# A change to a kernel

A Trainium2 kernel in raw Bass. Each change is traced through the code before it is run; then its result is given, and at the end why.

## The inputs

The reference program's inputs, by name, type and shape:

~~~text
x: float32 [32, 256, 128]
adj: float32 [32, 256, 256]
L0_gnn_w_se: float32 [3, 128]
L0_gnn_b_se: float32 [3]
L0_gnn_conv1_w: float32 [128, 128, 1]
L0_gnn_bn1_g: float32 [128]
L0_gnn_bn1_b: float32 [128]
L0_gnn_bn1_m: float32 [128]
L0_gnn_bn1_v: float32 [128]
L0_gnn_conv2_w: float32 [128, 128, 17]
L0_gnn_bn2_g: float32 [128]
L0_gnn_bn2_b: float32 [128]
L0_gnn_bn2_m: float32 [128]
L0_gnn_bn2_v: float32 [128]
L0_gnn_w_msg: float32 [128, 128]
L0_gnn_b_msg: float32 [128]
L0_gnn_w_ih: float32 [384, 256]
L0_gnn_b_ih: float32 [384]
L0_gnn_w_hh: float32 [384, 128]
L0_gnn_b_hh: float32 [384]
~~~

## The kernel

This version passes the check below. Parts that the changes do not touch are left out, as marked.

~~~python
from contextlib import ExitStack
import numpy as np
import concourse.bass as bass
from concourse import mybir
ALU = mybir.AluOpType
ACT = mybir.ActivationFunctionType
F32 = mybir.dt.float32
F32R = mybir.dt.float32r
P = 128
B = 32
N = 256
TAPS = 17
# ... lines 13 to 16 left out
C = GB * N
# ... lines 18 to 20 left out
JP = PAD // PH
CH = 512
NC = C // CH
MB = N // P
NB = CH // P
TG = TAPS // 4
SL = GB * J
QS = SL // NC
RUN = QS - 4 * JP
KIND = 16
# ... lines 31 to 38 stand in the diff
PRODUCTS = [
    (H3, S0123, True), (D2, S02, True), (D3, S13, False),
    (E1, S01, True), (F0, 0, True), (E3, S23, False),
    (F1, 1, False), (F2, 2, False), (F3, 3, False),
]
NP = len(PRODUCTS)
# ... lines 45 to 57 left out
def build(nc, xt_d, xn_d, adj_d, first_d, wsm_d, wcv_d, idn_d, bmsg_d, out_d):
    with ExitStack() as ctx:
        def sb(name, shape, dt=F32):
            return ctx.enter_context(nc.sbuf_tensor(name, shape, dt))
        def sem(name):
            return ctx.enter_context(nc.semaphore(name))
        x = sb("x", [P, C])
        xr = sb("xr", [P, 4, CH])
        xs, r = xr[:, 0:2, :], xr[:, 2:4, :]
        x_hi, x_lo = sb("x_hi", [P, C], F32R), sb("x_lo", [P, C], F32R)
# ... lines 68 to 74 stand in the diff
        cw_hi = sb("cw_hi", [P, TAPS + NSUM * TG, P], F32R)
        cw_lo = sb("cw_lo", [P, TAPS + NSUM * TG, P], F32R)
        w_hl = sb("w_hl", [P, 2, NW, P], F32R)
        w_hi, w_lo = w_hl[:, 0], w_hl[:, 1]
        first = sb("first", [P, P + MW + NPAR])
        w_first, wm, cst = first[:, 0:P], first[:, P:P + MW], first[:, P + MW:]
        idn = sb("idn", [P, P])
        vec = sb("vec", [P, NVEC])
        bias_rows = sb("bias_rows", [P, MW])
        idn4 = bias_rows[:, 0:P]
        S = sb("S", [P, Q, MB, 4, 4])
        sq3, sq, sqn = sb("sq3", [P, MB * 4, 3]), sb("sq", [P, MB * 4, 1]), sb("sqn", [P, MB * 4, 1])
# ... lines 87 to 96 stand in the diff
        mv = first[:, 96:P].rearrange("p (n s) -> p n s", s=2)
        rstd = mv[:, :, 1]
        shift = mv[:, :, 0].rearrange("p (n s) -> p n s", s=NB)
# ... lines 100 to 105 stand in the diff
        taps = xn
        tapsum = [x[:, i * CH:(i + 1) * CH].rearrange("p (g o) -> p g o", g=TG) for i in range(4)]
# ... lines 108 to 110 left out
        bmsg = z[0:2, 1, P:P + MW]
        w_hhr = z[:, 1, CH - P:CH]
        bank = [ctx.enter_context(nc.psum_tensor(f"bank{i}", [P, CH], F32)) for i in range(8)]
        conv1_bank = bank[0]
        msg_bank = [bank[1], bank[7]]
        lr_bank = [bank[6], bank[5]]
        turn_bank = [bank[6], bank[6], bank[6], bank[1]]
        turn_final_bank = [bank[0], bank[0], bank[1], bank[7]]
        r_bank, z_bank, in_bank, hn_bank = bank[2], bank[3], bank[4], bank[5]
        dist_bank = bank[2:6]
        z_final_bank = [bank[3], bank[2]]
        nmp_bank = bank[1]
        shared_bank, side_bank = bank[6], [bank[7], bank[0]]
# ... lines 124 to 144 left out
        nmp_done, mhi_ready, m_ready = sem("nmp_done"), sem("mhi_ready"), sem("m_ready")
        d_ready, vahi_ready, va_ready = sem("d_ready"), sem("vahi_ready"), sem("va_ready")
        h3hi_ready, h3_ready = sem("h3hi_ready"), sem("h3_ready")
        bn1_ready, idn_loaded, hhr_ready = sem("bn1_ready"), sem("idn_loaded"), sem("hhr_ready")
        elow_ready, ehigh_ready = sem("elow_ready"), sem("ehigh_ready")
# ... lines 150 to 156 stand in the diff
        bias_spread, bias_kept, bias_set = sem("bias_spread"), sem("bias_kept"), sem("bias_set")
        e_ready, ef_ready, vbhi_ready, vb_ready = sem("e_ready"), sem("ef_ready"), sem("vbhi_ready"), sem("vb_ready")
        slot_diff, slot_hi, slot_lo = sem("slot_diff"), sem("slot_hi"), sem("slot_lo")
        conv2_done, copy_ready, p_ready = sem("conv2_done"), sem("copy_ready"), sem("p_ready")
# ... lines 161 to 170 left out
        def chunk(t, k):
            return t[:, k * CH:(k + 1) * CH]
        def nodes(t, b, mb):
            return t[:, b * N + mb * P:b * N + (mb + 1) * P]
        def both_blocks(bank):
            return bank[:, 0:MB * MW].rearrange("p (m c) -> p m c", m=MB)
        def part(t, s, k):
            return t[:, s, k * QS:(k + 1) * QS]
        def early(t, s, n, k):
            return t[:, k * CH + s * QS:k * CH + (s + n) * QS].rearrange("p (s m) -> p s m", s=n)
        def late(t, s, k):
            return t[:, s - F0, k * QS:(k + 1) * QS]
# ... lines 183 to 194 stand in the diff
            return t.rearrange("p (h m b) -> p m h b", h=2, b=2)
# ... lines 196 to 202 stand in the diff
            return H[:, c, :].rearrange("p (k m) -> p k m", k=NC)[:, :, 2 * JP:2 * JP + RUN]
        def grid(t):
            return t.rearrange("p (k m) -> p k m", k=NC)
        def odd_e(k):
            return EF[:, k % 2, 0:4, :].rearrange("p (a two) (m h b) -> p a two m h b", two=2, h=2, b=2)[:, :, 1]
        def odd_nodes(k):
            return odd_e(k)[:, :, :, 1]
        def halved(k):
            return EF[:, k % 2, 0:4, :].rearrange("p (a two) j -> p a two j", two=2)[:, :, 0, :]
        def f32(ap):
            return ap.bitcast(F32)
        @block.sync
        def _(sp):
            def load_x(g, k):
                sp.dma_start(chunk(x, k), xt_d[g, :, k * CH:(k + 1) * CH]).then_inc(x_loaded[k], 16)
            def load_xs(g, k):
                sp.dma_start(xs[:, k % 2], xt_d[g, :, k * CH:(k + 1) * CH]).then_inc(xs_loaded[k % 2], 16)
# ... lines 220 to 222 left out
            def load_adj(g, pair):
                sp.dma_start(adj[:, pair % 2], adj_d[g, pair]).then_inc(adj_loaded[pair % 2], 16)
# ... lines 225 to 228 left out
            def store_last(g):
                def rows(a, b):
                    return out_d[g, :, a:b, :], xn[:, a:b, :]
                sp.wait_ge(out_ready, 4 * g + 1)
                sp.dma_start(*rows(0, NB)).then_inc(out_stored[0], 16)
                for k in (1, 2):
                    sp.wait_ge(act_out_ready, k)
                    sp.dma_start(*rows(NB * k, NB * k + NB)).then_inc(out_stored[k], 16)
                k = NC - 1
                sp.wait_ge(out_ready, 4 * g + 2)
                sp.dma_start(*rows(NB * k, NB * k + 2)).then_inc(out_stored[k], 16)
                sp.wait_ge(out_ready, 4 * g + 3)
                sp.dma_start(*rows(NB * k + 2, NB * k + NB)).then_inc(out_stored[k], 16)
            def load_adj_late(g, pair):
                sp.wait_ge(a_ready, 8 * g + 2 * pair - 2)
# ... lines 244 to 298 left out
        def _(pe):
            def mm(out, lhs, rhs, start=False, stop=False):
                return nc.tensor.matmul(out, lhs, rhs, start=start, stop=stop, skip_group_check=True)
            def three(out, w_h, w_l, v_h, v_l, start, stop):
                mm(out, w_h, v_h, start=start)
                mm(out, w_h, v_l)
                return mm(out, w_l, v_h, stop=stop)
# ... lines 306 to 314 left out
            def spread(bank, cols, start):
                rows = bmsg_r[:, :].rearrange("p (o d) -> p o d", o=1).broadcast_to([P, cols // MW, MW])
                return mm(bank[:, 0:cols].rearrange("p (m c) -> p m c", c=MW), ones_r[:, :], rows, start=start)
            def messages(g, b, first=False):
# ... lines 319 to 324 left out
                bank, k = msg_first_bank[b] if first else msg_bank[b % 2], b // 2
# ... lines 326 to 329 left out
                for mb in range(MB):
                    own = src.rearrange("p (n b) -> p b n", b=2)[:, b % 2, mb * P:(mb + 1) * P]
                    last = mm(out[:, mb], own, wm[:, :], stop=(mb == MB - 1))
                last.then_inc(msg_done, 1)
            def keep_bias():
                pe.wait_ge(msg_ready, 5)
                spread(msg_first_bank[4], MW, True).then_inc(bias_spread, 1)
# ... lines 337 to 346 left out
            def distances(g, q, first=False):
# ... lines 348 to 353 left out
                for mb in range(MB):
                    for i in range(4):
                        rows = slice(32 * i, 32 * i + KIND)
# ... lines 357 to 360 left out
            def gather(g, b, first):
                pair = b // 2
# ... lines 363 to 368 left out
                elif b % 2 == 0:
                    pe.wait_ge(m_ready, 4 * g + pair)
                for mb in range(MB):
                    last = mm(nmp_bank[:, :].rearrange("p (n b) -> p b n", b=2)[:, b % 2], msg[:, b, mb, :],
# ... lines 373 to 382 stand in the diff
                for wh, wl, s in taps:
                    at = HQ * (i >= NTE) + 2 * s
                    vh, vl = (t[:, i, :, at:at + RUN // 2] for t in (T_hi, T_lo))
                    last = three(bank, wh, wl, vh, vl, s == 0, False)
                last.then_inc(third_done, 1)
            def halves(n, extra, bank):
                slot, f = PRODUCTS[n][0:2]
                i = THIRD[slot]
                out = bank[:, :].rearrange("p (x h b) -> p h x b", h=2, b=2)
                for t in range(TG + extra):
                    w = TAPS - 1 if t == TG else (4 * t + f if f < 4 else TAPS + TG * (f - 4) + t)
                    m = t // 2
                    at = (2 * (t % 2) if i >= NTE else 1 + t % 2) * HQ + 2 * m
                    vh, vl = (v[:, i, :, at:at + RUN // 2].rearrange("p k (m b) -> p k m b", b=2) for v in (T_hi, T_lo))
                    last = three(out[:, t % 2].rearrange("p (k m) b -> p k m b", k=NC), cw_hi[:, w, :], cw_lo[:, w, :],
                                 vh, vl, False, t == TG + extra - 1)
                last.then_inc(conv2_done, 1)
            def conv2(g, n, first):
                slot, f, extra = PRODUCTS[n]
                if n == 0:
                    pe.wait_ge(h3_ready, 4 * g + 4)
                elif n == 1:
# ... lines 405 to 407 left out
                elif n == 3:
                    pe.wait_ge(vb_ready, 4 * g)
                if first:
                    pe.wait_ge(cw_ready, n + 1)
# ... lines 412 to 428 stand in the diff
                elif n in SIDES:
                    out = side_bank[SIDES.index(n)]
                else:
                    out = side_bank[PHASES.index(n) % 2]
                for t in range(TG + extra):
                    w = 4 * t if t == TG else (4 * t + f if f < 4 else TAPS + TG * (f - 4) + t)
                    if slot in THIRD:
                        vh, vl = (v[:, THIRD[slot], :, 2 * t:2 * t + RUN] for v in (T_hi, T_lo))
                    else:
                        vh, vl = (whole(v, slot, QS)[:, :, 2 * t:2 * t + RUN]
                                  for v in ((ec_hi, ec_lo) if slot < NE else (V_hi, V_lo)))
                    last = three(out[:, :], cw_hi[:, w, :], cw_lo[:, w, :], vh, vl, n in SHARED and t == 0,
                                 t == TG + extra - 1)
                last.then_inc(conv2_done, 1)
# ... lines 443 to 467 left out
            def mix_stage(g, first):
                for n in (0, 1, 3, 2, 4, 5, 6, 7, 8) if first else range(NP):
# ... lines 470 to 472 left out
                    elif n == 0:
# ... lines 474 to 478 left out
                    elif n == 2:
                        pe.wait_ge(exp_ready, 8 * g + 4)
                        pe.wait_ge(vb_ready, 4 * g)
                        third(g, 0)
# ... lines 483 to 488 stand in the diff
                        if n == 4:
                            pe.wait_ge(pre_ready, 2 * g)
                            distances(g, 1)
                        gather(g, n - 2, first)
# ... lines 493 to 503 stand in the diff
                if k >= 1:
                    pe.wait_ge(r_ready, 4 * g + k)
                part(r_bank, HHR, xk, start=True)
                if k >= 1:
                    pe.wait_ge(hn_ready, 4 * g + k)
                part(hn_bank, HHN, xk, start=True, stop=True)
                if k >= 1:
                    pe.wait_ge(z_ready, 4 * g + k)
                part(z_bank, HHZ, xk, start=True).then_inc(gx_done, 1)
# ... lines 513 to 518 left out
                if k >= 1:
                    part(r_bank, ICR, ck, stop=True).then_inc(rhn_done, 1)
# ... lines 521 to 530 left out
                if k == 0:
                    pe.wait_ge(c_ready, 4 * g + 4)
                    part(r_bank, ICR, ck, stop=True).then_inc(rhn_done, 1)
                part(in_bank, ICN, ck, stop=True).then_inc(in_done, 1)
                if k == 0 and not last:
                    conv1(g + 1, k)
                part(z_bank, ICZ, ck, stop=True).then_inc(z_done, 1)
            def turn(g, k, last):
# ... lines 539 to 541 left out
                elif k in (1, 2):
                    pe.wait_ge(y_ready, 4 * g + k)
                elif k == NC - 1 and not last:
                    pe.wait_ge(msg_ready, 8 * g + 15)
                for j in range(NB):
                    turned = nc.tensor.transpose(turn_bank[k][:, j * P:(j + 1) * P],
                                                 r[:, k % 2, j * P:(j + 1) * P], idn[:, :])
# ... lines 549 to 555 stand in the diff
                part(r_bank, HHR, xk, start=True)
                part(r_bank, IMR, mk)
                pe.wait_ge(hn_ready, 4 * g + k)
                part(hn_bank, HHN, xk, start=True, stop=True)
                part(r_bank, ICR, ck, stop=True).then_inc(rhn_done, 1)
                turn(g, k - 1, True)
                pe.wait_ge(narg_ready, 4 * g + k)
                part(in_bank, IMN, mk, start=True)
                part(in_bank, ICN, ck, stop=True).then_inc(in_done, 1)
                pe.wait_ge(z_ready, 4 * g + k)
                pe.wait_ge(r_ready, 4 * g + k + 1)
# ... lines 567 to 573 stand in the diff
                k = NC - 1
                pe.wait_ge(idn4_ready, 1)
# ... lines 576 to 598 left out
            def warm(out, n, blocks):
                rows = ones_r[:, :].rearrange("p (o d) -> p o d", o=1).broadcast_to([P, blocks, P])
# ... lines 601 to 621 left out
        def _(act):
            def v(c):
                return vec[:, c:c + 1]
            def split_x(g, k, first):
# ... lines 626 to 632 left out
                nc.scalar.activation(chunk(x_hi, k), src, ACT.Copy).then_inc(xhi_ready, 1)
            def relu1(g, k, first=False):
                act.wait_ge(conv1_done, 4 * g + k + 1)
                src = (conv1_first_bank[k] if first else conv1_bank)[:, :].rearrange("p (c m) -> p c m", c=PH)
                dst = H[:, :, k * QS + 2 * JP:k * QS + 2 * JP + RUN]
                nc.scalar.activation(dst, src, ACT.Relu, bias=v(SH1), scale=v(SC1)).then_inc(h_ready, 1)
            def message(g, b, first=False):
# ... lines 640 to 642 left out
                nc.scalar.activation(S[:, b // 4, :, b % 4, :], out[:, :, P:MW], ACT.Copy).then_inc(msg_ready, 1)
            def set_bias(g, b):
# ... lines 645 to 648 left out
                rows = bias_rows[:, :].rearrange("p (o d) -> p o d", o=1).broadcast_to([P, MB, MW])
                nc.scalar.activation(both_blocks(msg_bank[b % 2]), rows, ACT.Copy).then_inc(bias_set, 1)
            def keep_bias():
                act.wait_ge(bias_spread, 1)
                nc.scalar.activation(bias_rows[:, :], msg_first_bank[4][:, 0:MW], ACT.Copy).then_inc(bias_kept, 1)
            def operands(g, q, first=False):
# ... lines 655 to 658 left out
                nc.scalar.activation(LR[:, :, :], src[:, :].rearrange("p (i n) -> p i n", i=2),
                                     ACT.Copy).then_inc(lr_ready, 1)
            def weights(g, b):
                act.wait_ge(dist_done, 8 * g + b + 1)
                if b >= 4:
                    act.wait_ge(nmp_done, 8 * g + b - 3)
# ... lines 665 to 673 stand in the diff
            def d_hi(g, k):
                act.wait_ge(d_ready, 4 * g + k + 1)
                nc.scalar.activation(early(ec_hi, D2, 2, k), EF[:, k % 2, 8:10, :],
                                     ACT.Copy).then_inc(vahi_ready, 1)
            def slot_high(slot, src, done, n):
                act.wait_ge(done, n)
                dst = T_hi[:, THIRD[slot], :, 0:QS] if slot in THIRD else whole(V_hi, slot, QS)
# ... lines 681 to 696 stand in the diff
                if j == 0 and side == 0 and not first:
                    act.wait_ge(msg_ready, 8 * g + 8)
                elif j == 1:
                    act.wait_ge(p_ready, 2 * g + side + 1)
                elif j == 2:
# ... lines 702 to 709 stand in the diff
            def half(g, side, first):
                act.wait_ge(conv2_done, NP * g + (4 if first and side == 1 else SIDES[side] + 1))
                nc.scalar.activation(P1[:, side, :], side_bank[side][:, :], ACT.Identity, bias=v(SH2),
                                     scale=v(SC2)).then_inc(p_ready, 1)
            def relu2(g, c):
                act.wait_ge(t_ready, 4 * g + c + 1)
                nc.scalar.activation(phase(c_hi, c), inner(c), ACT.Relu).then_inc(chi_ready, 1)
# ... lines 717 to 722 left out
            def mix_stage(g, first):
                if first:
                    slot_high(E1, E_all[:, 1], elow_ready, 1)
                    act.wait_ge(hhr_loaded, 16)
                    nc.scalar.activation(w_hi[:, 1, :], w_hhr, ACT.Copy).then_inc(whi_ready, 1)
# ... lines 728 to 734 left out
                    nc.scalar.activation(tw_hi[:, 0:2 * NTE, :], tapsum3, ACT.Copy).then_inc(twhi_ready, 1)
# ... lines 736 to 760 left out
                    shared(g, 2, 1)
# ... lines 762 to 771 left out
                    return
                shared(g, 0, 0)
# ... lines 774 to 790 stand in the diff
                normalise_rows(g - 1, 0)
                normalise_rows(g - 1, 1)
# ... lines 793 to 814 left out
            def gru_stage(g, last):
                for k in range(NC):
# ... lines 817 to 848 left out
                    if final:
                        for h in range(2):
                            half = slice(h * N, (h + 1) * N)
# ... lines 852 to 856 left out
            act.dma_start(xr[:, 0], xt_d[0, :, 0:CH]).then_inc(xs_loaded[0], 16)
            rest = xr[:, 1:4, :].rearrange("p k n -> p (k n)")
            act.dma_start(rest, xt_d[0, :, CH:]).then_inc(xs_loaded[1], 16)
            act.wait_ge(first_loaded, 16)
            nc.scalar.activation(w_hi[:, 0, :], w_first, ACT.Copy).then_inc(whi_ready, 1)
            sums = cw_hi[:, TAPS:, :].rearrange("p (s g) o -> p s g o", g=TG)
            def sum_hi(s):
                nc.scalar.activation(sums[:, s], tapsum[s], ACT.Copy, scale=-1.0 if s == 2 else 1.0).then_inc(cwhi_ready, 1)
            def tap_hi(f):
                dst, src = (t[:, 0:TAPS - 1, :].rearrange("p (g k) o -> p g k o", k=4)[:, :, f] for t in (cw_hi, taps))
# ... lines 867 to 874 stand in the diff
                nc.scalar.activation(w_hi[:, NF:, :], w_rest.rearrange("p (a b) -> p a b", b=P),
                                     ACT.Copy).then_inc(whi_ready, 1)
# ... lines 877 to 885 left out
            nc.scalar.activation(cw_hi[:, TAPS - 1:TAPS, :], last_tap, ACT.Copy).then_inc(cwhi_ready, 1)
# ... lines 887 to 912 left out
        def _(pool):
            def rsqrt(dst, src, eps, n):
                shape = [P, dst.shape[1]]
                nc.gpsimd.tensor_tensor(dst, src, eps.broadcast_to(shape), ALU.add).then_inc(eps_added, 1)
                pool.wait_ge(eps_added, n)
                return nc.gpsimd.tensor_tensor(dst, dst, pconst[:, 2:3].broadcast_to(shape), ALU.pow)
            def pair(t, c):
                return t[:, c:c + 2]
            steps = [0]
            def step(dst, a, b, op):
                nc.gpsimd.tensor_tensor(dst, a, b, op).then_inc(pool_step, 1)
# ... lines 924 to 929 left out
            rsqrt(pair(vec, ISD1), pair(cst, V1), pconst[:, 0:1], 1).then_inc(eps_added, 1)
            pool.wait_ge(eps_added, 2)
            step(pair(vec, SC1), pair(vec, ISD1), pair(cst, G1), ALU.mult)
            step(pair(vec, TM1), pair(vec, SC1), pair(cst, M1), ALU.mult)
            nc.gpsimd.tensor_tensor(pair(vec, SH1), pair(cst, B1), pair(vec, TM1), ALU.subtract).then_inc(bn1_ready, 1)
            pool.wait_ge(bn1_ready, 1)
            half_c = pconst[:, 3:4]
            step(pair(vec, TM1), pair(cst, BIR), pair(cst, BHR), ALU.add)
            step(pair(vec, BR), pair(vec, TM1), half_c.broadcast_to([P, 2]), ALU.mult)
            nc.gpsimd.tensor_tensor(vec[:, BH:BH + 1], cst[:, BHN:BHN + 1], half_c, ALU.mult).then_inc(vec_ready, 1)
            def chunk_rstd(g, k):
                pool.wait_ge(mv_ready, 4 * g + k + 1)
                rsqrt(rstd[:, NB * k:NB * k + NB], mv[:, NB * k:NB * k + NB, 1], pconst[:, 1:2],
# ... lines 943 to 955 stand in the diff
                for k in range(NC):
# ... lines 957 to 962 left out
            for h in range(2):
                pool.wait_ge(eps_ready, h + 1)
                at = NB * (NC - 1) + 2 * h
                last = rstd[:, at:at + 2]
                nc.gpsimd.tensor_tensor(last, last, pconst[:, 2:3].broadcast_to([P, 2]), ALU.pow).then_inc(rstd_ready, 1)
        @block.vector
        def _(dve):
# ... lines 970 to 979 left out
            def setup_small():
                rows = H[:, :, :].rearrange("p c (k m) -> p (c k) m", k=NC)
                nc.vector.memset(f32(ones_r[:, :]), 0.0).then_inc(warm_ready, 1)
                dve.wait_ge(warm_ready, 1)
                nc.vector.memset(f32(ones_r[0:2, :]), 1.0).then_inc(warm_ready, 1)
                nc.vector.memset(rows[:, :, 0:2 * JP], 0.0)
                nc.vector.memset(rows[:, :, 2 * JP + RUN:QS], 0.0).then_inc(warm_ready, 1)
# ... lines 987 to 991 left out
                TT(w_lo[:, 0, :], w_first, f32(w_hi[:, 0, :]), ALU.subtract).then_inc(small_ready, 1)
            def setup_messages():
# ... lines 994 to 996 left out
                STT(bmsg_r[0:2, :], f32(bmsg_r[0:2, :]), con(KNM, 2), bmsg, ALU.mult,
                    ALU.add).then_inc(small_ready, 1)
# ... lines 999 to 1004 left out
            def setup_hhr_lo():
                dve.wait_ge(whi_ready, 2)
                TT(w_lo[:, 1, :], w_hhr, f32(w_hi[:, 1, :]), ALU.subtract).then_inc(hhr_ready, 1)
# ... lines 1008 to 1015 left out
            def setup_third():
                dst = tapsum3.rearrange("p (i s) o -> p i s o", i=NTE)
# ... lines 1018 to 1021 left out
            def setup_third_lo():
                dve.wait_ge(twhi_ready, 1)
                TT(tw_lo[:, 0:2 * NTE, :], tapsum3, f32(tw_hi[:, 0:2 * NTE, :]), ALU.subtract).then_inc(tw_ready, 1)
# ... lines 1025 to 1028 left out
            def setup_tap_lo(f, n):
                dve.wait_ge(cwhi_ready, n)
                dst, src, hi = (t[:, 0:TAPS - 1, :].rearrange("p (g k) o -> p g k o", k=4)[:, :, f]
                                for t in (cw_lo, taps, cw_hi))
                return STT(dst, src, -1.0 if f % 2 else 1.0, f32(hi), ALU.mult, ALU.subtract)
            def split_x(g, k, first):
                dve.wait_ge(xhi_ready, 4 * g + k + 1)
                src = chunk(x, k) if first else xs[:, k % 2]
                TT(chunk(x_lo, k), src, f32(chunk(x_hi, k)), ALU.subtract).then_inc(x_ready, 1)
            def shifted(a, n, q):
                flat = H[:, :, :].rearrange("p a b -> p (a b)")
                at = a * SL + q * QS + 2
                return flat[:, at:at + n * SL].rearrange("p (a b) -> p a b", a=n)[:, :, 0:QS]
            def early_differences(g, k):
                dve.wait_ge(h_ready, 4 * g + k + 1)
                TT(EF[:, k % 2, 8, :], part(H, 2, k), part(H, 3, k), ALU.subtract)
                TT(EF[:, k % 2, 9, :], part(H, 3, k), shifted(0, 1, k)[:, 0], ALU.subtract).then_inc(d_ready, 1)
# ... lines 1046 to 1054 left out
            def slots_e_high():
                flat = H[:, :, :].rearrange("p a b -> p (a b)")
# ... lines 1057 to 1065 left out
            def slot_low(slot, src, n):
                dve.wait_ge(slot_hi, n)
                dst, hi = ((t[:, THIRD[slot], :, 0:QS] for t in (T_lo, T_hi)) if slot in THIRD
                           else (whole(t, slot, QS) for t in (V_lo, V_hi)))
                TT(dst, src.rearrange("p (k m) -> p k m", k=NC), f32(hi), ALU.subtract).then_inc(slot_lo, 1)
            def late_differences_e(g, k):
                cols = slice(k * QS, (k + 1) * QS)
                TT(EF[:, k % 2, 0:2, :], H[:, 0:2, cols], H[:, 2:4, cols], ALU.subtract)
                TT(EF[:, k % 2, 2:4, :], H[:, 2:4, cols], shifted(0, 2, k), ALU.subtract).then_inc(e_ready, 1)
            def late_differences_f(g, k):
                dve.wait_ge(e_ready, 4 * g + k - 3)
                first_e = EF[:, k % 2, :, :].rearrange("p a b -> p (a b)")[:, 2:QS + 2]
# ... lines 1078 to 1086 stand in the diff
                TT(out[:, :, 0], even, odd, ALU.subtract)
                TT(out[:, :, 1, 0:HQ // 2 - 1], even[:, :, 1:], odd[:, :, 0:HQ // 2 - 1], ALU.subtract).then_inc(ef_ready, 1)
                dve.wait_ge(odd_step, 4 * g + k - 3)
                TT(ahead, ahead, behind, ALU.subtract).then_inc(third_ready, 1)
# ... lines 1091 to 1105 stand in the diff
                dve.wait_ge(t_ready, 4 * g + side + 1)
                out, own = (b[:, :].rearrange("p (x h b) -> p x h b", h=2, b=2) for b in (side_bank[side], shared_bank))
                odd = hn[:, 0, side * (CH // 2):(side + 1) * (CH // 2)].rearrange("p (x o b) -> p x o b", o=1, b=2)
                TT(out, own, odd.broadcast_to([P, CH // 4, 2, 2]), ALU.add).then_inc(copy_ready, 1)
            def rows(g, q, first=False):
                dve.wait_ge(msg_ready, 8 * g + 4 * q + 4)
                if not first or q == 1:
                    dve.wait_ge(lr_done, 2 * g + q)
                s = S[:, q].rearrange("p m b c -> p (m b) c")[:, :, 0:3]
                s2 = s.rearrange("p e (o c) -> p e o c", o=1).broadcast_to([P, MB * 4, 2, 3])
                left, right = (U[:, i].rearrange("p m b k -> p (m b) k") for i in range(2))
                hi, lo = (left[:, :, c:c + 6].rearrange("p e (o c) -> p e o c", o=2) for c in (0, 6))
                twice = right[:, :, 0:12].rearrange("p e (o h c) -> p e o h c", o=2, h=2)
                at = 6 * g + 3 * q
                nc.vector.tensor_copy(hi, s2)
                TT(sq3[:, :, :], s, s, ALU.mult).then_inc(rows_step, 1)
                dve.wait_ge(rows_step, at + 1)
                TT(lo, s2, f32(hi), ALU.subtract)
                TS(twice[:, :, :, 0, :], f32(hi), 2.0, None, ALU.mult)
                TT(sq[:, :, :], sq3[:, :, 0:1], sq3[:, :, 1:2], ALU.add).then_inc(rows_step, 1)
                dve.wait_ge(rows_step, at + 2)
                TS(twice[:, :, :, 1, :], f32(lo), 2.0, None, ALU.mult)
                for dst in (sqn[:, :, :], left[:, :, SQH:SQH + 1], right[:, :, SQH + 2:SQH + 3]):
                    last = STT(dst, sq[:, :, :], -1.0, sq3[:, :, 2:3], ALU.mult, ALU.subtract)
                last.then_inc(rows_step, 1)
                dve.wait_ge(rows_step, at + 3)
                TT(left[:, :, SQL:SQL + 1], sqn[:, :, :], f32(left[:, :, SQH:SQH + 1]), ALU.subtract)
                TT(right[:, :, SQL + 2:SQL + 3], sqn[:, :, :], f32(right[:, :, SQH + 2:SQH + 3]),
                   ALU.subtract).then_inc(rows_ready, 1)
            def mask(g, b):
                if b % 2 == 0:
                    dve.wait_ge(adj_loaded[b // 2 % 2], 32 * g + 16 * (b // 4) + 16)
                dve.wait_ge(exp_ready, 8 * g + b + 1)
                TT(A[b % 4], A[b % 4], adj[:, b // 2 % 2, b % 2].rearrange("p m n -> p (m n)"),
# ... lines 1140 to 1146 stand in the diff
                TT(inner(c), grid(P1[:, c % 2, :]), phase(x[:, :], c), ALU.add).then_inc(t_step, 1)
            def conv_sum(g, c, first):
                dve.wait_ge(conv2_done, NP * g + PHASES[c] + 1)
                dve.wait_ge(t_step, 4 * g + 4)
                STT(inner(c), grid(side_bank[c % 2][:, :]), v(SC2 if c < 2 else NSC2), inner(c), ALU.mult,
                    ALU.add).then_inc(t_ready, 1)
            def conv_lo(g, c):
                dve.wait_ge(chi_ready, 4 * g + c + 1)
                STT(phase(c_lo, c), inner(c), 0.0, f32(phase(c_hi, c)), ALU.max, ALU.subtract).then_inc(c_ready, 1)
            def node_rows(k):
                return xn[:, NB * k:NB * k + NB, :]
            def residual(g, k):
                dve.wait_ge(turn_done, 4 * g + k + 1)
                dve.wait_ge(xn_loaded[k], 16 * g + 16)
                STT(node_rows(k), node_rows(k), 4.0, turn_bank[k][:, :].rearrange("p (a d) -> p a d", a=NB), ALU.mult,
                    ALU.add).then_inc(y_ready, 1)
# ... lines 1163 to 1177 left out
            def norm_shift(g, k):
                at = slice(NB * k, NB * k + NB)
                dve.wait_ge(rstd_ready, 4 * g + k + 1)
                STT(mv[:, at, 0], mv[:, at, 0], -1.0, rstd[:, at], ALU.mult, ALU.mult).then_inc(shift_ready, 1)
            def final_chunk(g):
# ... lines 1183 to 1187 left out
                STT(hk, rk, 1.0, hk, ALU.add, ALU.mult).then_inc(gated_ready, 1)
                dve.wait_ge(gated_ready, 4 * g + k + 1)
                dve.wait_ge(in_done, 4 * g + k + 1)
                TT(hk, hk, in_bank[:, :], ALU.add).then_inc(narg_ready, 1)
# ... lines 1192 to 1194 left out
                TT(rk, chunk(x, k), hk, ALU.subtract).then_inc(diff_ready, 1)
# ... lines 1196 to 1198 left out
                for h in range(2):
                    half = slice(h * N, (h + 1) * N)
                    dve.wait_ge(z_ready, 4 * g + k + 1 + h)
                    STT(rk[:, half], zk[:, half], -1.0, rk[:, half], ALU.add, ALU.mult).then_inc(f_ready, 1)
                for h in range(2):
                    rows = range(NB * k + 2 * h, NB * k + 2 * h + 2)
# ... lines 1205 to 1213 left out
                    at = slice(rows[0], rows[0] + 2)
                    TS(rstd[:, at], mv[:, at, 1], 4.0 * EPS, None, ALU.add).then_inc(eps_ready, 1)
# ... lines 1216 to 1224 left out
            def mix_stage(g, prev):
# ... lines 1226 to 1228 left out
                def stats_done(k):
                    norm(lambda: dve.wait_ge(stats_ready, 4 * prev + k + 1))
# ... lines 1231 to 1291 left out
                late_differences(2)
                late_differences(3)
# ... lines 1294 to 1309 stand in the diff
                base(g, 2, first)
                norm_stats(prev, 3)
                stats_done(3)
# ... lines 1313 to 1316 left out
                norm_shift(prev, 0)
                norm_shift(prev, 1)
# ... lines 1319 to 1326 stand in the diff
                mask(g, 6)
                sums_lo(g, 1)
                add_third(g, 0)
                conv_lo(g, 0)
                mask(g, 7)
# ... lines 1332 to 1340 left out
            def gru_stage(g, last):
                for k in range(NC):
# ... lines 1343 to 1345 left out
                    rk, zk, hk = r[:, k % 2, :], z[:, k % 2, :], hn[:, k % 2, :]
                    if last and k == 2:
# ... lines 1348 to 1353 stand in the diff
                    if not last and k in (1, 2):
# ... lines 1355 to 1357 left out
                        h3_lo(g + 1, k)
# ... lines 1359 to 1366 stand in the diff
                        early_differences(g + 1, k)
                        h3_lo(g + 1, k)
                    dve.wait_ge(n_ready, 4 * g + k + 1)
                    TT(rk, chunk(x, k), hk, ALU.subtract).then_inc(diff_ready, 1)
# ... lines 1371 to 1374 left out
                    STT(rk, zk, -1.0, rk, ALU.add, ALU.mult).then_inc(f_ready, 1)
# ... lines 1376 to 1394 left out
            TT(tapsum[4], tapsum[0], tapsum[3], ALU.add).then_inc(tapsum_ready, 1)
# ... lines 1396 to 1423 left out
    return negate, np.eye(P, dtype=np.float32)
# ... lines 1425 to 1460 left out
~~~

## The check

Each version is built for the chip and then run in the instruction-level simulator with its race detector on. The run must end, and the outputs must be finite and agree with the reference within bounds. A version can fail by a data race, a semaphore race, a deadlock, NaN or inf, wrong values, a read of memory that it has not written, or a refusal by the build. The simulator fills memory that was never written with NaN and refuses most reads of bytes that still belong to an earlier tile. The race detector takes semaphore waits and drains, with what follows from them, as order. Queue order serves between TensorE's matmuls and transposes, except in the row-tile case below; on another engine it does not order a compute instruction's write after an earlier compute instruction's read, whatever the distance. It also counts as data races, when nothing orders them, two engines on one PSUM bank and 32-partition quadrant, reads included; two matmuls from different row tiles of one tiling mode into one bank and quadrant; and two Pool instructions in which different Q7 cores both read or both write the same 16 partitions, the cores being counted from each operand's start partition. A wait on an engine's compute instruction covers its earlier compute instructions. Most reads of SBUF or PSUM bytes last written under another tensor's name are refused, padding included.

## Change 1, to the kernel above

~~~diff
--- before.py
+++ after.py
@@ -31,8 +31,9 @@
 Q = GB // 4
 MW = P + 4
 D2, D3, H3, F0, F1, F2, F3, E1, E3 = range(9)
-NE, NV, NT, NTE = 3, 2, 4, 2
-THIRD = {7: 0, 8: 1, 5: 2, 6: 3}
+NE, NV, NT, NTE = 3, 1, 5, 2
+THIRD = {7: 0, 8: 1, 3: 2, 5: 3, 6: 4}
+PAIRS = ((2, 0), (3, 2), (4, 3))
 HQ = QS // 2
 S01, S02, S13, S23, S0123 = range(4, 9)
 NSUM = 5
@@ -68,7 +69,7 @@
         xn = sb("xn", [P, C // P, P])
         adj = sb("adj", [P, 2, 2, MB, N])
         H = sb("H", [P, PH, SL])
-        EF = sb("EF", [P, 2, 11, QS])
+        EF = sb("EF", [P, 2, 12, QS])
         V_hi, V_lo = sb("V_hi", [P, NV, SL], F32R), sb("V_lo", [P, NV, SL], F32R)
         T_hi, T_lo = sb("T_hi", [P, NT, NC, 3 * HQ], F32R), sb("T_lo", [P, NT, NC, 3 * HQ], F32R)
         tw_hi, tw_lo = sb("tw_hi", [P, NT * 2, P], F32R), sb("tw_lo", [P, NT * 2, P], F32R)
@@ -87,10 +88,9 @@
         U = sb("U", [P, 2, MB, 4, 32], F32R)
         LR = sb("LR", [P, 2, N], F32R)
         msg = sb("msg", [P, GB, MB, P])
-        m_hi, m_lo = sb("m_hi", [P, 2 * CH], F32R), sb("m_lo", [P, 2 * CH], F32R)
         ec_hi, ec_lo = sb("ec_hi", [P, C + CH], F32R), sb("ec_lo", [P, C + CH], F32R)
         c_hi, c_lo = ec_hi[:, CH:], ec_lo[:, CH:]
-        ones_r, bmsg_r = m_hi[:, 0:P], m_hi[:, P:P + MW]
+        ones_r, bmsg_r = V_hi[:, 0, 0:P], V_hi[:, 0, P:P + MW]
         z, hn = sb("z", [P, 2, CH]), sb("hn", [P, 2, CH])
         A = [z[:, 0], r[:, 0], z[:, 1], r[:, 1]]
         stats = first[:, 0:96].rearrange("p (n s) -> p n s", s=6)
@@ -100,6 +100,7 @@
         pconst = sb("pconst", [P, 5])
         ef = EF[:, :, :, :].rearrange("p u a b -> p (u a b)")
         P1 = hn
+        f0_odd = EF[:, 0, 8:10, :].rearrange("p r j -> p (r j)")[:, 0:CH // 2]
         E_all = ef[:, 0:4 * SL].rearrange("p (c j) -> p c j", c=4)
         F_one = ef[:, 4 * SL:5 * SL]
         w_rest = ef[:, 0:(NW - NF) * P]
@@ -150,7 +151,7 @@
         hhr_loaded = sem("hhr_loaded")
         third_done, pre_ready = sem("third_done"), sem("pre_ready")
         odd_step, third_ready, vchi_ready, vc_ready = sem("odd_step"), sem("third_ready"), sem("vchi_ready"), sem("vc_ready")
-        thirds_kept = sem("thirds_kept")
+        thirds_kept, first_kept, add_ready = sem("thirds_kept"), sem("first_kept"), sem("add_ready")
         f_step = sem("f_step")
         tsum_ready, twhi_ready, tw_ready = sem("tsum_ready"), sem("twhi_ready"), sem("tw_ready")
         idn4_ready, eps_ready = sem("idn4_ready"), sem("eps_ready")
@@ -183,12 +184,15 @@
         def whole(t, s, width):
             if s < NE:
                 return t[:, 0:C].rearrange("p (k m) -> p k m", k=NC)[:, :, s * QS:s * QS + width]
-            return t[:, s - F0, :].rearrange("p (k m) -> p k m", k=NC)[:, :, 0:width]
+            return t[:, s - F1, :].rearrange("p (k m) -> p k m", k=NC)[:, :, 0:width]
         def pair_sums(t, k):
-            if k < 2:
-                at = k * (3 * HQ)
-                return (T_hi if t is m_hi else T_lo)[:, k].rearrange("p k m -> p (k m)")[:, at:at + CH]
-            return t[:, (k - 2) * CH:(k - 1) * CH]
+            if k < NC - 1:
+                at = (3 * HQ) * (k > 0)
+                return t[:, k].rearrange("p k m -> p (k m)")[:, at:at + CH]
+            flat = t[:, 3:5].rearrange("p a k m -> p a (k m)")
+            return flat[:, :, 6 * HQ:6 * HQ + CH // 2]
+        def nmp_as(t):
+            return nmp_bank[:, :] if len(t.shape) == 2 else nmp_bank[:, :].rearrange("p (a n) -> p a n", a=2)
         def tap_pairs(f):
             return taps[:, 0:TAPS - 1, :].rearrange("p (s two k) o -> p s two k o", two=2, k=4)[:, :, :, f]
         def nodes_apart(t):
@@ -196,7 +200,7 @@
         def nodes_woven(t):
             return t.rearrange("p (m h b) -> p m h b", h=2, b=2)
         def next_diff(k):
-            return EF[:, k % 2, 10, :].rearrange("p (a j) -> p a j", a=2)[:, :, 0:HQ - 2]
+            return EF[:, k % 2, 10:12, :].rearrange("p r (a j) -> p (r a) j", a=2)[:, 0:3, 0:HQ - 2]
         def phase(t, c):
             return t.rearrange("p (k c m) -> p c k m", k=NC, c=PH)[:, c]
         def inner(c):
@@ -373,10 +377,11 @@
                               A[b % 4][:, mb * N:(mb + 1) * N], start=(b % 2 == 0 and mb == 0), stop=(mb == MB - 1))
                 last.then_inc(nmp_done, 1)
             def third(g, i):
-                n = (3, 5, 7, 8)[i]
+                n = (3, 5, 4, 7, 8)[i]
                 if i == NTE:
                     pe.wait_ge(tw_ready, 2)
-                bank = dist_bank[(0, 1, 0, 0)[i]][:, CH // 2 * (i == 3):CH // 2 * (i == 3) + CH // 2]
+                at = CH // 2 * (i in (2, 4))
+                bank = dist_bank[(0, 1, 1, 0, 0)[i]][:, at:at + CH // 2]
                 taps = [(tw_hi[:, 2 * i + s], tw_lo[:, 2 * i + s], s) for s in range(2)]
                 if PRODUCTS[n][2]:
                     taps.append((cw_hi[:, TAPS - 1], cw_lo[:, TAPS - 1], 2))
@@ -412,17 +417,19 @@
                 if n == 0 and not first:
                     pe.wait_ge(y_ready, 4 * g - 1)
                 if n in (1, 2):
-                    pe.wait_ge(copy_ready, 6 * g + n)
+                    pe.wait_ge(copy_ready, n if first else 5 * g + 1 + n)
                 elif n == 3 and first:
                     pe.wait_ge(copy_ready, 2)
+                elif n == 4 and not first:
+                    pe.wait_ge(add_ready, g)
                 elif n >= 4:
-                    pe.wait_ge(copy_ready, 6 * g + (3, 4, 4, 5, 6)[n - 4])
+                    pe.wait_ge(copy_ready, (3, 4, 4, 5, 6)[n - 4] if first else 5 * g + (0, 4, 4, 5, 6)[n - 4])
                 if n in SHARED[1:] and not first:
                     pe.wait_ge(pre_ready, 2 * g - 2 + SHARED.index(n))
                     halves(n, extra, shared_bank)
                     return
-                if n >= 7 and not first:
-                    halves(n, extra, side_bank[n - 7])
+                if n in (4, 7, 8) and not first:
+                    halves(n, extra, side_bank[n == 8])
                     return
                 if n in SHARED:
                     out = shared_bank
@@ -483,6 +490,8 @@
                         third(g, 1)
                         turn_rows(g, 1)
                     elif n == 3:
+                        pe.wait_ge(vc_ready, 4 * g)
+                        third(g, 2)
                         gather(g, 0, first)
                         gather(g, 1, first)
                     elif n in (4, 6, 8):
@@ -493,11 +502,10 @@
                         gather(g, n - 1, first)
                     elif n == 5:
                         pe.wait_ge(exp_ready, 8 * g + 5)
-                        pe.wait_ge(vc_ready, 4 * g)
-                        third(g, 2)
                         third(g, 3)
+                        third(g, 4)
             def gates(g, k, last):
-                xk, mk, ck = ((f(a, k), f(b, k)) for f, a, b in ((chunk, x_hi, x_lo), (pair_sums, m_hi, m_lo), (chunk, c_hi, c_lo)))
+                xk, mk, ck = ((f(a, k), f(b, k)) for f, a, b in ((chunk, x_hi, x_lo), (pair_sums, T_hi, T_lo), (chunk, c_hi, c_lo)))
                 def part(out, w, v, start=False, stop=False):
                     return three(out[:, :], w_hi[:, w, :], w_lo[:, w, :], v[0], v[1], start, stop)
                 pe.wait_ge(x_ready, 4 * g + k + 1)
@@ -549,7 +557,7 @@
                 turned.then_inc(turn_done, 1)
             def gates_final(g):
                 k = NC - 1
-                xk, mk, ck = ((f(a, k), f(b, k)) for f, a, b in ((chunk, x_hi, x_lo), (pair_sums, m_hi, m_lo), (chunk, c_hi, c_lo)))
+                xk, mk, ck = ((f(a, k), f(b, k)) for f, a, b in ((chunk, x_hi, x_lo), (pair_sums, T_hi, T_lo), (chunk, c_hi, c_lo)))
                 def part(out, w, v, start=False, stop=False):
                     return three(out[:, :], w_hi[:, w, :], w_lo[:, w, :], v[0], v[1], start, stop)
                 pe.wait_ge(r_ready, 4 * g + k)
@@ -567,7 +575,7 @@
                 for h in range(2):
                     half = slice(h * N, (h + 1) * N)
                     for w, v in ((HHZ, xk), (IMZ, mk), (ICZ, ck)):
-                        last = three(z_final_bank[h][:, half], w_hi[:, w, :], w_lo[:, w, :], v[0][:, half], v[1][:, half],
+                        last = three(z_final_bank[h][:, half], w_hi[:, w, :], w_lo[:, w, :], *((t[:, half] if len(t.shape) == 2 else t[:, h]) for t in v),
                                      w == HHZ, w == ICZ)
                     last.then_inc(z_done, 1)
             def turn_final(g):
@@ -665,9 +673,9 @@
                 nc.scalar.activation(A[b % 4], dist_bank[b % 4][:, :], ACT.Exp).then_inc(exp_ready, 1)
             def sums_hi(g, pair):
                 act.wait_ge(nmp_done, 8 * g + 2 * pair + 2)
-                if pair < 2:
-                    act.wait_ge(conv2_done, NP * g + (4, 6)[pair])
-                nc.scalar.activation(pair_sums(m_hi, pair), nmp_bank[:, :], ACT.Copy).then_inc(mhi_ready, 1)
+                act.wait_ge(conv2_done, NP * g + (4, 6, 6, 9)[pair])
+                dst = pair_sums(T_hi, pair)
+                nc.scalar.activation(dst, nmp_as(dst), ACT.Copy).then_inc(mhi_ready, 1)
             def h3_hi(g, k):
                 act.wait_ge(h_ready, 4 * g + k + 1)
                 nc.scalar.activation(early(ec_hi, H3, 1, k)[:, 0], part(H, 3, k), ACT.Copy).then_inc(h3hi_ready, 1)
@@ -681,16 +689,19 @@
                 nc.scalar.activation(dst, src.rearrange("p (k m) -> p k m", k=NC), ACT.Copy).then_inc(slot_hi, 1)
             def late_hi(g, k):
                 act.wait_ge(ef_ready, 4 * g + k - 3)
-                nc.scalar.activation(V_hi[:, :, k * QS:(k + 1) * QS], EF[:, k % 2, 4:6, :], ACT.Copy)
+                nc.scalar.activation(V_hi[:, 0, k * QS:(k + 1) * QS], EF[:, k % 2, 4, :], ACT.Copy)
                 nc.scalar.activation(T_hi[:, 0:NTE, k, 0:HQ].rearrange("p a (m b) -> p a m b", b=2), odd_nodes(k), ACT.Copy)
                 nc.scalar.activation(T_hi[:, 0:NTE, k, HQ:], halved(k), ACT.Copy).then_inc(vbhi_ready, 1)
+            def keep_first(g):
+                act.wait_ge(third_done, 5 * g - 2)
+                nc.scalar.activation(f0_odd, dist_bank[1][:, CH // 2:], ACT.Copy).then_inc(first_kept, 1)
             def keep_thirds(g):
-                act.wait_ge(third_done, 4 * g)
+                act.wait_ge(third_done, 5 * g)
                 act.wait_ge(t_step, 4 * g + 4)
                 nc.scalar.activation(hn[:, 0, :], dist_bank[0][:, :], ACT.Copy).then_inc(thirds_kept, 1)
             def late_hi_f(g, k):
                 act.wait_ge(third_ready, 4 * g + k - 3)
-                nc.scalar.activation(T_hi[:, NTE:, k, 0:QS], EF[:, k % 2, 6:8, :], ACT.Copy)
+                nc.scalar.activation(T_hi[:, NTE:, k, 0:QS], EF[:, k % 2, 5:8, :], ACT.Copy)
                 nc.scalar.activation(T_hi[:, NTE:, k, QS:QS + HQ - 2], next_diff(k), ACT.Copy).then_inc(vchi_ready, 1)
             def shared(g, j, side, first=False):
                 act.wait_ge(conv2_done, NP * g + (3 if first and j == 1 else SHARED[j] + 1))
@@ -702,8 +713,10 @@
                     act.wait_ge(t_ready, 4 * g + side + 1)
                 nc.scalar.activation(side_bank[side][:, :], shared_bank[:, :], ACT.Copy).then_inc(copy_ready, 1)
             def pre(g, i):
-                act.wait_ge(third_done, 4 * g - 3 + i)
-                act.wait_ge(copy_ready, 6 * g + 2 * i + 2)
+                act.wait_ge(third_done, 5 * g - (4, 2)[i])
+                act.wait_ge(copy_ready, 5 * g + 3 + i)
+                if i == 1:
+                    act.wait_ge(add_ready, g)
                 src = dist_bank[i][:, 0:CH // 2].rearrange("p (x o b) -> p x o b", o=1, b=2).broadcast_to([P, CH // 4, 2, 2])
                 nc.scalar.activation(shared_bank[:, :].rearrange("p (x h b) -> p x h b", h=2, b=2), src,
                                      ACT.Copy).then_inc(pre_ready, 1)
@@ -774,17 +787,17 @@
                 late_hi(g, 2)
                 shared(g, 0, 1)
                 weights(g, 0)
+                late_hi(g, 3)
                 weights(g, 1)
-                late_hi(g, 3)
+                late_hi_f(g, 2)
+                late_hi_f(g, 3)
                 weights(g, 2)
                 weights(g, 3)
                 half(g, 0, first)
-                late_hi_f(g, 2)
                 pre(g, 0)
                 operands(g, 1)
                 half(g, 1, first)
-                late_hi_f(g, 3)
-                shared(g, 1, 0)
+                keep_first(g)
                 shared(g, 1, 1)
                 pre(g, 1)
                 sums_hi(g, 0)
@@ -867,8 +880,8 @@
                 nc.scalar.activation(dst, src, ACT.Copy, scale=-1.0 if f % 2 else 1.0).then_inc(cwhi_ready, 1)
             def pair_taps_hi():
                 act.wait_ge(tsum_ready, 2)
-                for i in (2, 3):
-                    last = nc.scalar.activation(tw_hi[:, 2 * i:2 * i + 2, :], tap_pairs(i)[:, :, 0], ACT.Copy)
+                for i, f in PAIRS:
+                    last = nc.scalar.activation(tw_hi[:, 2 * i:2 * i + 2, :], tap_pairs(f)[:, :, 0], ACT.Copy)
                 last.then_inc(twhi_ready, 1)
             def gates_hi():
                 act.wait_ge(gatesw_loaded, 16)
@@ -943,13 +956,14 @@
                       4 * g + k + 3).then_inc(rstd_ready, 1)
             pool.wait_ge(cw_ready, NP)
             step(tap_pairs(3)[:, :, 0], tap_pairs(3)[:, :, 0], tap_pairs(3)[:, :, 1], ALU.add)
+            nc.gpsimd.tensor_tensor(tap_pairs(0)[:, :, 0], tap_pairs(0)[:, :, 0], tap_pairs(0)[:, :, 1], ALU.add)
             nc.gpsimd.tensor_tensor(tap_pairs(2)[:, :, 0], tap_pairs(2)[:, :, 0], tap_pairs(2)[:, :, 1], ALU.add)
             nc.gpsimd.tensor_scalar(tap_pairs(3)[:, :, 0], tap_pairs(3)[:, :, 0], -1.0, None,
                                     ALU.mult).then_inc(tsum_ready, 1)
             pool.wait_ge(tsum_ready, 2)
             pool.wait_ge(twhi_ready, 2)
-            for f in (2, 3):
-                at = slice(2 * f, 2 * f + 2)
+            for i, f in PAIRS:
+                at = slice(2 * i, 2 * i + 2)
                 last = nc.gpsimd.tensor_tensor(tw_lo[:, at, :], tap_pairs(f)[:, :, 0], f32(tw_hi[:, at, :]), ALU.subtract)
             last.then_inc(tw_ready, 1)
             with pool.Fori(0, NG - 1) as g:
@@ -1078,9 +1092,10 @@
                 e = [EF[:, k % 2, i, :] for i in range(8)]
                 TT(nodes_apart(e[7]), nodes_woven(e[3]), nodes_woven(first_e), ALU.subtract)
                 TT(nodes_apart(e[6]), nodes_woven(e[2]), nodes_woven(e[3]), ALU.subtract)
-                TT(EF[:, k % 2, 4:6, :], EF[:, k % 2, 0:2, :], EF[:, k % 2, 1:3, :], ALU.subtract).then_inc(f_step, 1)
+                TT(nodes_apart(e[5]), nodes_woven(e[0]), nodes_woven(e[1]), ALU.subtract)
+                TT(e[4], e[1], e[2], ALU.subtract).then_inc(f_step, 1)
                 dve.wait_ge(f_step, 4 * g + k - 3)
-                ahead, behind = EF[:, k % 2, 6:8, 0:HQ], EF[:, k % 2, 6:8, HQ:]
+                ahead, behind = EF[:, k % 2, 5:8, 0:HQ], EF[:, k % 2, 5:8, HQ:]
                 TT(next_diff(k), ahead[:, :, 2:], behind[:, :, 0:HQ - 2], ALU.subtract).then_inc(odd_step, 1)
                 even, odd = odd_e(k)[:, :, :, 0], odd_nodes(k)
                 out = halved(k).rearrange("p a (s m b) -> p a s m b", s=2, b=2)
@@ -1091,15 +1106,22 @@
             def late_lo(g, k):
                 cols = slice(k * QS, (k + 1) * QS)
                 dve.wait_ge(vbhi_ready, 4 * g + k - 3)
-                TT(V_lo[:, :, cols], EF[:, k % 2, 4:6, :], f32(V_hi[:, :, cols]), ALU.subtract)
+                TT(V_lo[:, 0, cols], EF[:, k % 2, 4, :], f32(V_hi[:, 0, cols]), ALU.subtract)
                 lo, hi = (t[:, 0:NTE, k, 0:HQ].rearrange("p a (m b) -> p a m b", b=2) for t in (T_lo, T_hi))
                 TT(lo, odd_nodes(k), f32(hi), ALU.subtract)
                 TT(T_lo[:, 0:NTE, k, HQ:], halved(k), f32(T_hi[:, 0:NTE, k, HQ:]), ALU.subtract).then_inc(vb_ready, 1)
             def late_lo_f(g, k):
                 dve.wait_ge(vchi_ready, 4 * g + k - 3)
-                TT(T_lo[:, NTE:, k, 0:QS], EF[:, k % 2, 6:8, :], f32(T_hi[:, NTE:, k, 0:QS]), ALU.subtract)
+                TT(T_lo[:, NTE:, k, 0:QS], EF[:, k % 2, 5:8, :], f32(T_hi[:, NTE:, k, 0:QS]), ALU.subtract)
                 TT(T_lo[:, NTE:, k, QS:QS + HQ - 2], next_diff(k), f32(T_hi[:, NTE:, k, QS:QS + HQ - 2]),
                    ALU.subtract).then_inc(vc_ready, 1)
+            def add_first(g):
+                dve.wait_ge(conv2_done, NP * g + 4)
+                dve.wait_ge(first_kept, g)
+                dve.wait_ge(p_ready, 2 * g + 1)
+                out, own = (b[:, :].rearrange("p (x h b) -> p x h b", h=2, b=2) for b in (side_bank[0], shared_bank))
+                odd = f0_odd.rearrange("p (x o b) -> p x o b", o=1, b=2)
+                TT(out, own, odd.broadcast_to([P, CH // 4, 2, 2]), ALU.add).then_inc(add_ready, 1)
             def add_third(g, side):
                 dve.wait_ge(conv2_done, NP * g + 6)
                 dve.wait_ge(thirds_kept, g)
@@ -1140,7 +1162,8 @@
                    ALU.mult).then_inc(a_ready, 1)
             def sums_lo(g, pair):
                 dve.wait_ge(mhi_ready, 4 * g + pair + 1)
-                TT(pair_sums(m_lo, pair), nmp_bank[:, :], f32(pair_sums(m_hi, pair)),
+                dst = pair_sums(T_lo, pair)
+                TT(dst, nmp_as(dst), f32(pair_sums(T_hi, pair)),
                    ALU.subtract).then_inc(m_ready, 1)
             def base(g, c, first):
                 dve.wait_ge(p_ready, 2 * g + c % 2 + 1)
@@ -1294,16 +1317,19 @@
                 late_lo(g, 2)
                 mask(g, 0)
                 late_lo(g, 3)
+                late_lo_f(g, 2)
+                late_lo_f(g, 3)
                 residual(prev, NC - 1)
                 mask(g, 1)
                 norm_stats(prev, 0)
                 mask(g, 2)
+                mask(g, 3)
+                add_first(g)
                 norm_stats(prev, 1)
+                stats_done(1)
                 for k in range(NC):
                     dve.wait_ge(x_loaded[k], 16 * g + 16)
                 base(g, 0, first)
-                stats_done(1)
-                mask(g, 3)
                 norm_mean(0)
                 norm_mean(1)
                 norm_stats(prev, 2)
@@ -1319,8 +1345,6 @@
                 sums_lo(g, 0)
                 norm_shift(prev, 2)
                 norm_shift(prev, 3)
-                late_lo_f(g, 2)
-                late_lo_f(g, 3)
                 mask(g, 4)
                 mask(g, 5)
                 conv_sum(g, 0, first)
@@ -1348,6 +1372,8 @@
                         normalise(g, 0)
                     if not last and k == 0:
                         split_x(g + 1, 0, False)
+                    if not last and k == 2:
+                        rows(g + 1, 0)
                     dve.wait_ge(r_ready, 4 * g + k + 1)
                     dve.wait_ge(hn_ready, 4 * g + k + 1)
                     STT(hk, rk, 1.0, hk, ALU.add, ALU.mult).then_inc(gated_ready, 1)
@@ -1359,8 +1385,6 @@
                     dve.wait_ge(gated_ready, 4 * g + k + 1)
                     dve.wait_ge(in_done, 4 * g + k + 1)
                     TT(hk, hk, in_bank[:, :], ALU.add).then_inc(narg_ready, 1)
-                    if not last and k == 2:
-                        rows(g + 1, 0)
                     if k >= 1:
                         residual(g, k - 1)
                     if not last and k < NC - 1:
~~~

### Trace

1. The diff, hunk by hunk.
- Constants: NV 2→1, NT 4→5, THIRD gains slot 3 (F0), new PAIRS.
- EF grows from 11 to 12 rows. m_hi and m_lo are removed. ones_r and bmsg_r move into V_hi[:, 0]. New view f0_odd lies in EF[:, 0, 8:10]. New semaphores first_kept and add_ready.
- whole offsets by F1. pair_sums lies wholly in T. nmp_as is new. next_diff holds three half-rows.
- third: five products, index 2 into the upper half of dist_bank[1].
- conv2: copy_ready counts become 5g-based, n=4 waits on add_ready and uses halves. third(g,2) moves to n==3.
- gates and gates_final read mk from T, which is 3-D for k=3.
- ScalarE: sums_hi waits (4,6,6,9), late_hi and late_hi_f rows, keep_first, keep_thirds and pre counts. shared(g,1,0) is removed and the order changes.
- Tap pairs for f=0 on Pool and ScalarE.
- VectorE: e[5] and e[4] swap roles, add_first is new, sums_lo is adapted, late_lo_f and mask(g,3) move earlier, rows(g+1,0) moves earlier.

2. Sizes. The range(4) loops and the 4g counts give NC=4, C=2048, GB=8. halves writes CH/2 columns per parity and reads NC·RUN/2, so RUN=128. next_diff must cover T[QS:QS+HQ-2] with `at+RUN//2` ≤ 3HQ. PAD and PH are left out, so JP=1 is assumed: QS=132, HQ=66, SL=528. Space per partition: EF +1056 B, V −4224, T +2·4·198·4 = +6336, tw +2048, m −8192. The net is −2976 B, so space shrinks.

3. Shapes. V_hi[:,0] needs P+MW = 260 ≤ 528. f0_odd needs 256 ≤ 264. pair_sums k=0 covers 0..512 of slot 0, and k=1,2 cover 198..710 ≤ 792. k=3 covers 396..652 of slots 3 and 4, shape [P,2,256], which matches nmp_as. next_diff takes 3 of 4 half-rows with 64 columns, and `ahead[:, :, 2:]` is [3,64]. In gates_final, `part` gives a 2-D out with a 3-D moving operand of 512 elements. The Trainium skill does not say whether the builder accepts unequal ranks, so this stays a build risk.

4. copy_ready counts. The old count per group was 6: four shared calls plus two add_third. One is removed, so a steady group gives 5 and the first group gives 6. Before group g the count is 6+5(g−1) = 5g+1, which is 6 for g=1.
- shared(0,0) raises it to 5g+2 and shared(0,1) to 5g+3, matching `5 * g + 1 + n` for n=1,2.
- shared(1,1) raises it to 5g+4, and the add_thirds to 5g+5 and 5g+6, matching (4,4,5,6).
- pre(0) waits 5g+3. pre(1) waits 5g+4 plus add_ready g.
The group ends at 5g+6 = 5(g+1)+1, so the count is consistent. VectorE's increments come after conv2_done 9g+6, which itself needs 5g+4, so the engines do not compete for a count.

5. third_done counts. Before g the count is 5(g−1), and the five calls raise it to 5g−4 … 5g. pre(0) waits 5g−4, pre(1) and keep_first wait 5g−2, keep_thirds waits 5g. For g=1 these are 1, 3 and 5, all reachable.

6. dist_bank[1] accumulation. third(2) has `s == 0` start into columns 256..512. The Trainium skill, "PSUM — Partial Sum Buffer", states that a starting matmul clears bits and not data, and third(1) is finished by then, so its sum survives. pre(1) reads the bank only after third(2), through 5g−2. Distances(g,1) overwrite after `pre_ready, 2 * g`, and keep_first precedes pre(g,1) on ScalarE, so that wait covers the read. side_bank[0] is seeded by VectorE and halves accumulates without start. This needs the bits set, and product 1 (SIDES) wrote that bank with start false. That state is unchanged by which engine seeds it.

7. Is there a cycle around `vc_ready, 4 * g` at n==3? TensorE needs late_lo_f(g,3), which needs late_hi_f(g,3). On ScalarE this precedes weights(2). TensorE at n==2 needs exp_ready 8g+4 and vb_ready, and on VectorE late_lo and late_lo_f precede residual(prev,3). residual needs turn(prev,3), whose place is left out but which is no longer ahead of late_lo_f. add_first needs conv2_done 9g+4, first_kept and p_ready 2g+1. The gathers at n==3 need masks 0 and 1, which come before add_first. keep_first follows half(g,1), which needs only product 2. No printed cycle exists.

8. add_first and PSUM. It reads shared_bank on VectorE after first_kept. ScalarE's next instruction, `shared(g, 1, 1)`, reads shared_bank too. Its waits are conv2_done at 9g+SHARED[1]+1 and `p_ready, 2 * g + side + 1` = 2g+2. SHARED[1] is 3, given the add_first wait 9g+4 and the add_third wait 9g+6 for SHARED[2]=5. half(g,1) on the same engine has already met the p_ready wait. No add_ready wait stands in shared's printed lines, whose branches for j==0,1,2 are all visible. One line of the j==2 branch region is left out, and it belongs to j==2.

9. Is there any order between the two reads? add_first waits on first_kept, which covers ScalarE only up to keep_first, and shared(g,1,1) comes after it. In the other direction, shared(g,1,1) waits on nothing from VectorE after add_first: p_ready comes from ScalarE and conv2_done 9g+4 comes from product 3. That product precedes the add_ready wait at n=4. The add_ready wait sits in pre(1), one instruction too late for this read. For g=1, both fire once conv2_done=13 and first_kept=1, both reading bank[6] on all 128 partitions. The check counts two engines on one bank and quadrant as a race, reads included. Before the change both reads were ScalarE's. By contrast, the two add_third reads are both on VectorE.

10. Earlier hazards, which could come first in group 0.
- ones_r and bmsg_r in V_hi: the first group's slot_high for F1 now writes V_hi[:,0] over them. Slot F0 goes to T. spread and warm read ones_r early, and keep_bias follows msg_ready 5. The waits before slot_high(F1) are left out, so the order cannot be confirmed.
- T slot 2 is written in the first group by slot_high through THIRD, 0:QS, and read at 2t..2t+RUN. TG+extra=5 reaches 8+128=136 > 132 for F0 with extra True. This suggests JP=2 (QS=136, HQ=68). With those values 3HQ=204, 204+512 ≤ 816 and 408+256 ≤ 816, so step 3 still holds, and f0_odd has 272 ≥ 256.
- sums_hi pair 2 overwrites slot 2 after 9g+6, which covers product 4. In group 0's order this also holds. Pair 3 waits 9g+9.

11. The remaining places.
- f0_odd overlays the rows that d_hi reads and early_differences writes. d_hi is on ScalarE in the earlier gru stage, followed by VectorE waits whose lines are left out. A second race is possible there.
- Pool's new add on tap_pairs(0) uses the same partitions per core, and tsum_ready on the later instruction covers it. tw index 2i matches PAIRS.
- The earlier rows(g+1,0) carries its own msg_ready and lr_done waits.

12. Weighing. The counts agree and no printed cycle exists. The bank[6] conflict between VectorE's add_first and ScalarE's shared(g,1,1) has no ordering in the printed lines and arises in group 1 on every schedule. The other candidates, ones_r under slot_high and f0_odd, would mostly show as races too. A build refusal for the 3-D operand is possible but unshown. The forecast is a data race.

Verdict before the run: it fails with a data race (chance of passing: 10 in 100).

### Result

The version failed with a data race.

~~~text
PsumBankConflict: PSUM bank conflict (core 0): DVE READ(bank6) and the earlier Activation READ(bank6) both use PSUM bank 6, partitions 0-31, and nothing orders them: the earlier instruction is Activation instruction #173 and engine DVE is only synchronized with Activation instructions through #172.
Prior Instruction I-1636 : ACT Activation wait:S[p_ready]>=R[Activation_tmp_1619] out=[dt.float32@bank0_set:[[512, 128], [1, 512]]] in=[dt.float32@bank6_set:[[512, 128], [1, 512]], 0, 1, 0] func=ActivationFunctionType.Copy  update:S[copy_ready]++1
Current Instruction I-2343 : DVE TensorTensor wait:S[p_ready]>=R[DVE_tmp_2243] out=[dt.float32@bank7_set:[[512, 128], [1, 512]]] in=[dt.float32@bank6_set:[[512, 128], [1, 512]], dt.float32@EF_set+1088:[[3264, 128], [2, 128], [0, 2], [1, 2]]] op=AluOpType.add  update:S[add_ready]++1
~~~

## Trying a fix

Step 9 found this: the DVE read of bank6 updating `add_ready` is `add_first`, and Activation #173, updating `copy_ready` with bank0 as output, is `shared(g, 1, 1)`. Synchronization stops at #172. A repair must put `add_ready` before that copy; `pre(g, 1)` waits one instruction late.

~~~diff
--- before.py
+++ after.py
@@ -799,4 +799,5 @@
                 half(g, 1, first)
                 keep_first(g)
+                act.wait_ge(add_ready, g)
                 shared(g, 1, 1)
                 pre(g, 1)
~~~

The copy now starts only after the VectorE read. `add_first` needs `first_kept`, product 3 and `p_ready`, all supplied before the new wait, and `mask(g, 3)` needs only earlier exponentials, so no printed cycle appears. No count or space changes. The fault may hide others: T slots holding pair sums while the next group's differences are written, or `rows(g+1, 0)` placed before a message it needs. Those rest on left-out lines, hence a moderate chance. Chance of passing: 62 in 100.

The patched version passed the check.

The run confirms that the added wait orders the two reads of `bank[6]` and builds no deadlock; the patched version was not run on a chip. The patch cures the fault. The try said that a repair "must put `add_ready` before that copy", which is too strict: the opposite order, with `add_first` waiting for the copy's `copy_ready`, would also keep the two reads apart. The patch gives up only the freedom of `shared(g, 1, 1)` to start before `add_first` completes. The later `act.wait_ge(add_ready, g)` in `pre` is left redundant. The other risks that the try named, which rested on left-out lines, did not show.

## Why change 1 failed

The rule comes from the check and from the Trainium skill, "PSUM — Partial Sum Buffer": two engines on one bank and quadrant collide, reads against reads included. Before the change `shared(g, 1, 0)` and `shared(g, 1, 1)` both read the bank on ScalarE, so no two engines met there. A chip would be harmed where the two reads overlap, with a collision error and wrong data read (not run on a chip).

The trace in hindsight. The forecast was right, and step 9 decided it. Step 2 rested on a guess: "QS=132, HQ=66, SL=528". The message's EF stride 3264 = 2·12·136 and offset 1088 = 8·136 give QS=136, HQ=68, SL=544; step 10 had already corrected QS and HQ. Step 3 used the same guess: `next_diff` takes 66 columns and not 64, `ahead[:, :, 2:]` is [3,66], `pair_sums` covers 204..716 of 816 for k=1,2 and 408..664 for k=3, and `f0_odd` has 272 columns to lie in; its bounds still hold. Step 2's "net is −2976 B" recounts to 1088 − 4352 + 6528 + 2048 − 8192 = −2880 B. Steps 7, 8, 10 and 11 rested on left-out lines. Step 8 was wrong that "One line of the j==2 branch region is left out": the diff prints that line, `act.wait_ge(t_ready, 4 * g + side + 1)`, and the copy after it, so `shared` is printed in full. The patched version keeps the 3-D operand, `ones_r` in `V_hi` and the `f0_odd` overlay, so the build accepts the operand and the check reports neither possible second race.

To carry over. When a change moves one of several reads of a PSUM bank to another engine, check that it is ordered, by a semaphore wait or what follows from one, against each access that another engine still makes to that bank and quadrant, reads included. Between two reads either order will do, but the wait must stand before the later access of each pair; a wait before the next write does not order two reads ahead of it.
